# A change to a kernel

A Trainium2 kernel in raw Bass. Each change is traced through the code before it is run; then its result is given, and at the end why.

## The inputs

From the reference program:

~~~python
kernel_name = 'mk_xattn_seq_d4_seqx_r8_0d7540'
~~~

The reference program's inputs, by name, type and shape:

~~~text
x: float32 [8, 128, 128]
ctx_1024: float32 [8, 128, 128]
mask_BxS2_ff1: float32 [8, 128]
L0_xattn_wq: float32 [128, 128]
L0_xattn_wk: float32 [128, 128]
L0_xattn_wv: float32 [128, 128]
L0_xattn_wo: float32 [128, 128]
L0_xattn_bo: float32 [128]
L0_xattn_ln_gamma: float32 [128]
L0_xattn_ln_beta: float32 [128]
L1_xattn_wq: float32 [128, 1024]
L1_xattn_wk: float32 [128, 1024]
L1_xattn_wv: float32 [128, 1024]
L1_xattn_wo: float32 [1024, 128]
L1_xattn_norm_w: float32 [128]
L2_xattn_qkv_w: float32 [384, 128]
L2_xattn_sa_out_w: float32 [128, 128]
L2_xattn_sa_out_b: float32 [128]
L2_xattn_r_w1: float32 [128, 128]
L2_xattn_r_b1: float32 [128]
L2_xattn_r_w2: float32 [1, 128]
L2_xattn_r_b2: float32 [1]
L2_xattn_ca_in_w: float32 [384, 128]
L2_xattn_ca_in_b: float32 [384]
L2_xattn_ca_out_w: float32 [128, 128]
L2_xattn_ca_out_b: float32 [128]
L2_xattn_ff_w1: float32 [512, 128]
L2_xattn_ff_b1: float32 [512]
L2_xattn_ff_w2: float32 [128, 512]
L2_xattn_ff_b2: float32 [128]
L2_xattn_n1_g: float32 [128]
L2_xattn_n1_b: float32 [128]
L2_xattn_n2_g: float32 [128]
L2_xattn_n2_b: float32 [128]
L2_xattn_n3_g: float32 [128]
L2_xattn_n3_b: float32 [128]
L3_xattn_Wq: float32 [16, 128, 8]
L3_xattn_bq: float32 [16, 8]
L3_xattn_Wk: float32 [16, 128, 8]
L3_xattn_bk: float32 [16, 8]
L3_xattn_Wv: float32 [16, 128, 8]
L3_xattn_bv: float32 [16, 8]
L3_xattn_Wo: float32 [128, 128]
L3_xattn_bo: float32 [128]
L3_xattn_gamma: float32 [128]
L3_xattn_beta: float32 [128]
~~~

## The kernel

This version passes the check below. Parts that the changes do not touch are left out, as marked.

~~~python
from contextlib import ExitStack
import numpy as np
import concourse.bass as bass
from concourse import mybir
P = 128
B = 8
T = B * P
HALF = T // 2
PAIR = 2 * P
H = 16
E = 8
HD = 64
NT = H * HD // P
FF = 512
BLOCK = 64
G = 32
TWO = 96
ROW_SUM = E
N_ITEM = 4 * B
HOLE = 3 * B
F32 = mybir.dt.float32
BF16 = mybir.dt.bfloat16
ACT = mybir.ActivationFunctionType
ALU = mybir.AluOpType
AX = mybir.AxisListType
PAD = -1e10
NEG = -float(2 ** 30)
CAUSAL = -1e30
MATS = ["k0", "q0", "v0", "o0", "v1", "a1", "q2", "k2", "v2", "o2", "qc", "kc", "vc", "oc", "q3", "k3",
        "v3", "o3", "r1", "o1", "f1", "f2"]
WIDTH = {"a1": 2 * H * HD, "v1": H * HD, "o1": H * HD, "f1": FF, "f2": FF}
MAT_AT = {}
# ... lines 33 to 36 left out
N_MAT = _at
COLS = ["norm_w", "n1_g", "n1_b", "n2_g", "n2_b", "n3_g", "n3_b", "bq_c", "bk_c", "bq_3", "bk_3",
        "r_b1", "r_w2", "r_b2", "f_b0", "f_b1", "f_b2", "f_b3"]
BIAS_AT = COLS.index("bq_c")
ROWS = ["bo_0", "g_0", "b_0", "bo_2", "bv_c", "bo_c", "b_ff", "bv_3", "bo_3", "g_3", "b_3"]
def build(nc, xt_d, x_d, ctxt_d, mask_d, wmat_d, wcol_d, wrow_d, out_d):
    ctx = ExitStack()
    with ctx:
        def sb(name, shape, dt=F32):
            return ctx.enter_context(nc.sbuf_tensor(name, shape, dt))
        sems = {}
        def sem(name):
            if name not in sems:
                sems[name] = ctx.enter_context(nc.semaphore(name))
            return sems[name]
# ... lines 52 to 57 left out
        resid = sb("resid", [P, B, P])
        xn = sb("xn", [P, B, P])
        xnT = sb("xnT", [P, T])
        ctxT = sb("ctxT", [P, T])
        qT = sb("qT", [P, T])
        kT = sb("kT", [P, 2, T])
        qm = sb("qm", [P, 4, T])
# ... lines 65 to 95 left out
        identF = sb("identF", [P, P])
        identB = sb("identB", [P, P], BF16)
        causal = sb("causal", [P, 2, P], BF16)
        psum = ctx.enter_context(nc.psum_tensor("psum", [P, 8, 512], F32))
        km = (km0, km1)
        maskbc = xn[:, :, :].rearrange("p b t -> p (b t)")
        up = probs[:, 2, 0:HALF].bitcast(BF16).rearrange("p (b c) -> p b c", c=P)
        def bank(n, k=1):
            return psum[:, n, :] if k == 1 else psum[:, n:n + k, :].rearrange("p a n -> p (a n)")
        def mat(name):
            return wmat[:, MAT_AT[name][0]:MAT_AT[name][1]]
        def col(name):
            i = COLS.index(name)
            return wcol[:, i:i + 1]
        def row(name, n=1):
            i = ROWS.index(name)
            return wrow[:, i * P:(i + 1) * P].unsqueeze(1).broadcast_to([P, n, P])
        def tok(ap):
            return ap.rearrange("p (b t) -> p b t", t=P)
        def rg(j):
            return slice(G * j, G * j + G)
        def bt(b):
            return slice(b * P, b * P + P)
        class Layer:
            def __init__(self, n, at, w, scale, vall, k_in, v_in, bv=None, bias=None):
                self.n, self.at, self.scale, self.vall, self.bv = n, at, scale, vall, bv
                self.q, self.k, self.v, self.o = ("q" + w, "k" + w, "v" + w, "o" + w)
                self.k_in, self.v_in = k_in, v_in
                self.slot = at % 2
                self.bq = bcol[:, bias:bias + 1] if bias is not None else None
                self.bk = bcol[:, bias + 1:bias + 2] if bias is not None else None
            PER = dict(q_mm=(2, 2, 4, 4), q_out=(2, 2, 4, 4), k_mm=(2, 2, 2, 2), k_out=(2, 2, 2, 2),
                       v_mm=(2, 2, 2, 2), v_out=(2, 2, 2, 2), km0=(64, 64, 64, 64), km1=(64, 64, 64, 64),
                       qm0=(64, 64, 64, 64), qm1=(0, 0, 64, 64), qm2=(64, 64, 64, 64), qm3=(0, 0, 64, 64))
            def past(self, what, n):
                return sem(what), sum(self.PER[what][:self.at]) + n
        L0 = Layer("L0", 0, "0", E ** -0.5, vall, ctxT, ctxT)
        L2 = Layer("L2", 1, "2", P ** -0.5, vall, xnT, xnT)
        LC = Layer("LC", 2, "c", E ** -0.5, tok(mat("v1")), ctxT, ctxT, "bv_c", 0)
        L3 = Layer("L3", 3, "3", E ** -0.5, vall, ctxT, ctxT, "bv_3", 2)
        LAYERS = (L0, L2, LC, L3)
        def layer(n):
            return LAYERS[n // B]
        def at(s, lo, hi):
            n = s if s < HOLE else s - 1
            return n if lo <= n < hi and s != HOLE else None
        def before(s):
            return s - 1 if s <= HOLE else s - 2
        def probs_of(n, half):
            return probs[:, 2 * (n % 2) + half, :]
        def o_bank(n):
            return bank(6 + n % 2)
        def m_turned(n):
            return bank(3)[:, 0:P // 2].bitcast(BF16)
        def data_of_S(n):
            L, b = layer(n), n % B
            if L in (L0, L2):
                g = b // 4
                return [L.past("q_out", g + 1), L.past(f"km{g}", 64)] if b % 4 == 0 else []
            out = [L.past("q_out", b // 2 + 1)] if b % 2 == 0 else []
            return out + ([L.past(f"km{b // 4}", 64)] if b % 4 == 0 else [])
        def data_of_T(n):
            L, b = layer(n), n % B
            if L in (L0, L2):
                return [L.past(f"qm{b // 2}", 64)] if b % 4 == 0 else []
            return [L.past(f"qm{b // 2}", 64)] if b % 2 == 0 else []
        FREED = {(0, 1): [(sem("kaug_out"), 1)],
                 (10, 1): [(sem("xnT_T2"), 2)], (11, 0): [L2.past("k_out", 2), L2.past("q_out", 2)],
                 (11, 1): [L2.past("v_out", 2)],
# ... lines 165 to 167 left out
                 (19, 1): [L3.past("v_out", 2)], (20, 0): [L3.past("k_out", 2)]}
        def freed(n, half, what, count):
            FREED.setdefault((n, half), []).append((what, count))
        for _n in range(B):
# ... lines 172 to 175 left out
        for _p in range(4):
            freed(14 + 2 * _p, 1, sem("xnT_TC"), _p + 1)
            freed(15 + 2 * _p, 0, *LC.past("q_out", _p + 1))
        freed(22, 1, sem("xnT_TF"), 1)
        freed(23, 0, sem("h_out"), 4)
        freed(23, 1, sem("ff_read"), 1)
        for _p in range(1, 4):
            freed(22 + 2 * _p, 0, sem("h_out"), 4 * _p + 4)
            freed(22 + 2 * _p, 1, sem("ff_read"), _p + 1)
            if _p < 3:
                freed(23 + 2 * _p, 0, sem("xnT_T3"), _p + 1)
                freed(23 + 2 * _p, 1, *L3.past("q_out", _p + 1))
        freed(29, 0, sem("xnT_T3"), 4)
        freed(29, 1, *L3.past("q_out", 4))
        def S_ready(e, n, half):
            if half == 0:
                for what, count in data_of_S(n):
                    e.wait_ge(what, count)
            if n == B:
                e.wait_ge(L1("exp_done"), 2 * B - 1 + half)
            elif n > 0:
                e.wait_ge(sem("max_done"), 2 * n + half - 1)
            if half and n not in (0, B):
                e.wait_ge(sem("mT_read"), n)
            for what, count in FREED.get((n, half), []):
                e.wait_ge(what, count)
# ... lines 202 to 224 left out
        def pe_scores(e, n, half, m, mhalf):
            if n is not None:
                L, b = layer(n), n % B
                S_ready(e, n, half)
                for j in (2 * half, 2 * half + 1):
                    s_mm = e.matmul(bank(j), qT[rg(j), bt(b)], km[L.slot][rg(j), :, bt(b)], start=True,
                                    stop=L in (LC, L3), skip_group_check=True)
                if L in (LC, L3):
                    s_mm.then_inc(sem("S_mm"), 1)
            if m is not None:
                M, b = layer(m), m % B
                T_ready(e, m, mhalf)
                for a in range(2):
                    j = 2 * mhalf + a
                    e.matmul(bank(4 + a), kT[rg(j), M.slot, bt(b)], qm[rg(j), :, bt(b)], start=True, stop=False,
                             skip_group_check=True)
            if n is not None and L in (L0, L2):
                if n == 0 and half == 0:
                    e.wait_ge(sem("kaug_out"), 1)
                for a in range(2):
                    s_mm = S_more(e, n, half, a)
                if L is L0:
                    s_mm.then_inc(sem("S_mm"), 1)
            if m is not None and M in (L0, L2):
                for a in range(2):
                    T_more(e, m, mhalf, a)
            if n is not None and L is L2:
                for j in (2 * half, 2 * half + 1):
                    s_mm = e.matmul(bank(j), identB[:, :], causal[:, 0, :].unsqueeze(1).broadcast_to([P, 4, P]),
                                    start=False, stop=True, skip_group_check=True)
                s_mm.then_inc(sem("S_mm"), 1)
            if m is not None:
                if M is L2:
                    for a in range(2):
                        e.matmul(bank(4 + a), identB[:, :], causal[:, 1, :].unsqueeze(1).broadcast_to([P, 4, P]),
                                 start=False, stop=False, skip_group_check=True)
                e.wait_ge(sem("mT_read"), m + 1)
                for i in range(4):
                    for a in range(2):
                        j = 2 * mhalf + a
                        mm = e.matmul(bank(4 + a)[:, bt(i)], sel[rg(j), i, :], mrow[rg(j), m % 2, :],
                                      start=False, stop=True, skip_group_check=True)
                mm.then_inc(sem("T_mm"), 1)
        def pe_mT(e, n):
            e.wait_ge(sem("split_done"), n + 1)
            e.transpose(m_turned(n), mp[:, n % 2, :], identB[:, :]).then_inc(sem("mT_mm"), 1)
# ... lines 271 to 286 left out
        def pe_back(e, n):
            e.wait_ge(sem("osum"), n + 1)
            for half in range(2):
                mm = e.transpose(o_bank(n)[:, bt(2 + half)], osum[:, n % 2, bt(half)], identF[:, :])
            mm.then_inc(sem("back_mm"), 1)
        def pe_onT(e, n):
            e.wait_ge(sem("onorm"), n + 1)
            e.transpose(o_bank(n)[:, 0:P], onorm[:, n % 2, :], identF[:, :]).then_inc(sem("onT_mm"), 1)
        def pe_z(e, n):
            e.wait_ge(sem("onT"), n + 1)
            e.matmul(o_bank(n)[:, P:2 * P], onT[:, n % 2, :], mat(layer(n).o),
                     start=True, stop=True).then_inc(sem("z_mm"), 1)
        def pe_attn(e, steps, lo, hi, even, odd):
            for s in steps:
                n, n1, n2 = at(s, lo, hi), at(s - 1, lo, hi), at(s - 2, lo, hi)
                n3, n4 = at(s - 3, lo, hi), at(s - 4, lo, hi)
                even(s)
                pe_scores(e, n, 0, n2, 1)
                if n3 is not None:
                    pe_back(e, n3)
                if n4 is not None:
                    pe_z(e, n4)
                if n1 is not None:
                    pe_mT(e, n1)
                odd(s)
                pe_scores(e, n, 1, n1, 0)
                if n3 is not None:
                    pe_onT(e, n3)
                if n2 is not None:
                    pe_V(e, n2)
        def act_mrow(e, n):
            e.wait_ge(sem("mT_mm"), n + 1)
            if n >= 2:
                e.wait_ge(sem("T_mm"), 2 * n - 2)
            e.copy(mrow[:, n % 2, :], m_turned(n)).then_inc(sem("mT_read"), 1)
        def act_exp(e, n, half):
            e.wait_ge(sem("T_mm"), 2 * n + half + 1)
            if n >= 2:
                e.wait_ge(sem("V_mm"), n - 1)
            e.activation(probs_of(n, half), bank(4, 2), ACT.Exp, scale=layer(n).scale)\
             .then_inc(sem("exp_done"), 1)
        def act_osum(e, n):
            e.wait_ge(sem("V_mm"), n + 1)
            if n >= 2:
                e.wait_ge(sem("back_mm"), n - 1)
            e.copy(osum[:, n % 2, :], o_bank(n)[:, 0:PAIR]).then_inc(sem("osum"), 1)
        def act_onT(e, n):
            e.wait_ge(sem("onT_mm"), n + 1)
            if n >= 2:
                e.wait_ge(sem("z_mm"), n - 1)
            e.copy(onT[:, n % 2, :], o_bank(n)[:, 0:P]).then_inc(sem("onT"), 1)
        def act_attn(e, steps, lo, hi, even, odd):
            for s in steps:
                n1, n2, n3 = at(s - 1, lo, hi), at(s - 2, lo, hi), at(s - 3, lo, hi)
                if n3 is not None:
                    act_osum(e, n3)
                even(s)
                if n2 is not None:
                    act_exp(e, n2, 1)
                if n1 is not None:
                    act_mrow(e, n1)
                odd(s)
                if n1 is not None:
                    act_exp(e, n1, 0)
                if n3 is not None:
                    act_onT(e, n3)
        def pool_v(e, n):
            L, b = layer(n), n % B
            e.wait_ge(*L.past("v_out", b // 4 + 1))
            if n >= 2:
                e.wait_ge(sem("V_mm"), n - 1)
            e.tensor_copy(
                vpad[:, n % 2, :, :].rearrange("p g (a c) -> p g a c", a=2)[:, :, :, 0:E],
                L.vall[:, b, :].rearrange("p (g a d) -> p g a d", a=2, d=E)).then_inc(sem("vpad_in"), 1)
# ... lines 361 to 377 left out
        def pool_attn(e, steps, lo, hi, extra):
            for s in steps:
                n, n1 = at(s, lo, hi), at(s - 1, lo, hi)
                if n1 is not None:
                    pool_v(e, n1)
                extra(s)
                if n is not None:
                    pool_split(e, n)
        def dve_max(e, n, half):
            e.wait_ge(sem("S_mm"), 2 * n + half + 1)
            if n >= 2 and half == 0:
                e.wait_ge(sem("split_done"), n - 1)
            e.tensor_reduce(maxs[:, n % 2, 8 * half:8 * half + 8],
                            bank(2 * half, 2).rearrange("p (h k) -> p h k", k=P), AX.X, ALU.max, negate=True)\
             .then_inc(sem("max_done"), 1)
        def dve_norm(e, n):
            o = o_bank(n)[:, PAIR:2 * PAIR].rearrange("p (h r) -> p h r", h=H)
            e.wait_ge(sem("back_mm"), n + 1)
            e.reciprocal(rsum[:, n % 2, :], o[:, :, ROW_SUM]).then_inc(sem("rsum"), 1)
            e.wait_ge(sem("rsum"), n + 1)
            if n >= 2:
                e.wait_ge(sem("onT_mm"), n - 1)
            e.tensor_tensor(onorm[:, n % 2, :].rearrange("p (h d) -> p h d", h=H), o[:, :, 0:E],
                            rsum[:, n % 2, :].unsqueeze(2).broadcast_to([P, H, E]), ALU.mult)\
             .then_inc(sem("onorm"), 1)
        def dve_z(e, n):
            L, b = layer(n), n % B
            e.wait_ge(sem("z_mm"), n + 1)
            e.wait_ge(sem(f"resid_{L.n}"), b // 4 + 1 if L in (L0, L2) else b // 2 + 1)
            e.tensor_tensor(x[:, b, :], o_bank(n)[:, P:2 * P], resid[:, b, :], ALU.add)\
             .then_inc(sem("z_read"), 1)
            dve_stats(e, L.n, b, sem("z_read"), n - b)
        def dve_stats(e, n, b, ready, past=0):
            e.wait_ge(ready, past + b + 1)
            e.bn_stats(stats6[:, b, :], x[:, b, :]).then_inc(sem(f"bn_{n}"), 1)
            e.wait_ge(sem(f"bn_{n}"), b + 1)
            e.bn_aggr(stats[:, b, :], stats6[:, b, :]).then_inc(sem(f"stats_{n}"), 1)
        def dve_attn(e, steps, lo, hi, even, odd):
            for s in steps:
                n, n3, n4 = at(s, lo, hi), at(s - 3, lo, hi), at(s - 4, lo, hi)
                even(s)
                if n is not None:
                    dve_max(e, n, 0)
                if n3 is not None:
                    dve_norm(e, n3)
                if n4 is not None:
                    dve_z(e, n4)
                odd(s)
                if n is not None:
                    dve_max(e, n, 1)
        def pool_resid(e, n, bias, b0, nb, ready, count):
            e.wait_ge(sem(ready), count)
            e.tensor_tensor(resid[:, b0:b0 + nb, :], x[:, b0:b0 + nb, :], row(bias, nb), ALU.add)\
             .then_inc(sem(f"resid_{n}"), 1)
        def pool_rstd(e, n, src, kind, eps, b0, nb):
            done = sem(f"rs_{n}")
            rs = rstd[:, b0:b0 + nb]
            count = 2 * (b0 // nb)
            e.wait_ge(sem(f"stats_{src}"), b0 + nb)
            if kind == "rms":
                e.wait_ge(sem(f"msq_{n}"), count + 2)
                var = meansq[:, b0:b0 + nb]
            else:
                var = stats[:, b0:b0 + nb, 1]
            e.tensor_scalar(rs, var, eps, None, ALU.add).then_inc(done, 1)
            e.wait_ge(done, count + 1)
            e.tensor_tensor(rs, rs, small[:, 0:1].broadcast_to([P, nb]), ALU.pow).then_inc(done, 1)
# ... lines 445 to 451 left out
        def dve_xn(e, n, kind, b0, nb):
            e.wait_ge(sem(f"rs_{n}"), 2 * (b0 // nb) + 2)
            for b in range(b0, b0 + nb):
                if kind == "rms":
                    e.tensor_scalar(xn[:, b, :], x[:, b, :], rstd[:, b:b + 1], None, ALU.mult)\
                     .then_inc(sem(f"xn_{n}"), 1)
                else:
                    e.tensor_scalar(xn[:, b, :], x[:, b, :], stats[:, b, 0:1], rstd[:, b:b + 1],
                                    ALU.subtract, ALU.mult).then_inc(sem(f"xn_{n}"), 1)
        def pe_turn(e, n, b0, nb, to, plain=False):
            if plain:
                e.wait_ge(sem("ff_read"), b0 // nb + 1)
            else:
                e.wait_ge(sem(f"xn_{n}"), b0 + nb)
            for b in range(nb):
                mm = e.transpose(bank(to)[:, bt(b)], (x if plain else xn)[:, b0 + b, :], identF[:, :])
            mm.then_inc(sem(f"turn_{n}"), 1)
        def act_turn(e, n, b0, nb, to, gain=None, bias=None):
            e.wait_ge(sem(f"turn_{n}"), b0 // nb + 1)
            e.activation(xnT[:, b0 * P:(b0 + nb) * P], bank(to)[:, 0:nb * P], ACT.Identity,
                         scale=col(gain) if gain else 1.0, bias=col(bias) if bias else 0.0)\
             .then_inc(sem(f"xnT_{n}"), 1)
        def pe_proj(e, L, name, b0, nb, to, c0=0):
            src = xnT if name == "q" else L.k_in
            for j in range(4):
                mm = e.matmul(bank(to)[rg(j), c0:c0 + nb * P], mat(L.q if name == "q" else L.k)[:, j::4],
                              src[:, b0 * P:(b0 + nb) * P], start=True, stop=True)
            mm.then_inc(sem(f"{name}_mm"), 1)
# ... lines 480 to 483 left out
        def act_proj(e, L, name, b0, nb, to, c0=0):
            e.wait_ge(*L.past(f"{name}_mm", b0 // nb + 1))
            out = qT if name == "q" else kT[:, L.slot, :]
            bias = L.bq if name == "q" else L.bk
            e.activation(out[:, b0 * P:(b0 + nb) * P], bank(to)[:, c0:c0 + nb * P], ACT.Identity,
                         bias=bias if bias is not None else 0.0).then_inc(sem(f"{name}_out"), 1)
        def act_v(e, L, g, to):
            e.wait_ge(*L.past("v_mm", g + 1))
            e.copy(L.vall[:, 4 * g:4 * g + 4, :], tok(bank(to))).then_inc(sem("v_out"), 1)
        def dve_v(e, L, g, to):
            e.wait_ge(*L.past("v_mm", g + 1))
            e.tensor_tensor(L.vall[:, 4 * g:4 * g + 4, :], tok(bank(to)), row(L.bv, 4), ALU.add)\
             .then_inc(sem("v_out"), 1)
        def dve_kept(e, name, g, src):
            out = qT if name == "q" else kT[:, L2.slot, :]
            e.tensor_tensor(
                out[:, g * HALF:(g + 1) * HALF].rearrange("p (b c t) -> p b c t", c=2, t=BLOCK),
                src.rearrange("p (b c t) -> p b c t", c=2, t=BLOCK),
                keep[:, :].unsqueeze(1).unsqueeze(3).broadcast_to([P, 4, 2, BLOCK]),
                ALU.mult).then_inc(sem(f"{name}_out"), 1)
        def send_rows(e, L, name, b0, nb, some=range(4)):
            e.wait_ge(*L.past(f"{name}_out", b0 // nb + 1))
            src = qT if name == "q" else kT[:, L.slot, :]
            to = qm if name == "q" else km[L.slot]
            cols = slice(b0 * P, (b0 + nb) * P)
            for i in some:
                e.dma_start(to[i::4, i, cols], src[i::4, cols]).then_inc(sem(f"{name}m{b0 // 4 if name == 'k' else b0 // 2}"), 16)
        u_of = (u_even, km0[:, :, :].rearrange("p i (c k) -> p (i c) k", k=PAIR))
        v1 = v1all
        pT = probs[:, 2:4, :]
# ... lines 514 to 517 left out
        a1 = mat("a1").rearrange("p (h n) -> p h n", n=P)
# ... lines 519 to 532 left out
        def v1_bank(c):
            return 4 + c % 4 if c < 4 else {4: 4, 5: 5, 6: 6, 7: 0}.get(c, 0 if c % 2 else 2)
# ... lines 535 to 598 left out
        def pe_zturn1(e, i):
            e.wait_ge(L1("z_out"), i + 1)
            for bb in range(2):
                mm = e.transpose(z1_bank(i)[:, bt(2 + bb)], z1[:, bt(bb)], identF[:, :])
            mm.then_inc(L1("zt_mm"), 1)
# ... lines 604 to 699 left out
        def dve_max1(e, b, half):
            e.wait_ge(L1("s_mm"), 2 * b + half + 1)
            if b == 0 and half == 0:
                e.wait_ge(sem("split_done"), B)
            e.tensor_reduce(maxs[:, b % 2, 8 * half:8 * half + 8],
                            bank(2 * half, 2).rearrange("p (h k) -> p h k", k=P), AX.X, ALU.max, negate=True)\
             .then_inc(L1("max_done"), 1)
# ... lines 707 to 737 left out
                if b + 1 < B:
                    dve_max1(e, b + 1, 1)
                more(b, 2)
        hT = mat("a1").rearrange("p (w c t) -> p w c t", w=2, c=4)
        def pe_f1(e, p):
            e.wait_ge(sem("xnT_TF"), p + 1)
            for c in range(4):
                mm = e.matmul(bank(c // 2)[:, c % 2 * PAIR:(c % 2 + 1) * PAIR], mat("f1")[:, bt(c)],
                              xnT[:, p * PAIR:(p + 1) * PAIR], start=True, stop=True)
                if c % 2:
                    mm.then_inc(sem("h_mm"), 1)
        def relu_act(e, p, c):
            e.wait_ge(sem("h_mm"), 2 * p + c // 2 + 1)
            e.activation(hT[:, p % 2, c, :], bank(c // 2)[:, c % 2 * PAIR:(c % 2 + 1) * PAIR], ACT.Relu,
                         bias=col(f"f_b{c}")).then_inc(sem("h_out"), 1)
        def pe_f2(e, p):
            e.wait_ge(sem("h_out"), 4 * p + 4)
            for b in range(2):
                for c in range(4):
                    mm = e.matmul(bank(2)[:, bt(b)], hT[:, p % 2, c, bt(b)], mat("f2")[:, bt(c)],
                                  start=(c == 0), stop=(c == 3))
            mm.then_inc(sem("f2_mm"), 1)
        def dve_ff(e, p):
            e.wait_ge(sem("f2_mm"), p + 1)
            e.wait_ge(sem("resid_FF"), p + 1)
            bs = slice(2 * p, 2 * p + 2)
            e.tensor_tensor(x[:, bs, :], tok(bank(2)[:, 0:PAIR]), resid[:, bs, :], ALU.add).then_inc(sem("ff_read"), 1)
        def free(e, s, odd):
            n = before(s + 1) if odd else before(s)
            e.wait_ge(sem("max_done"), 2 * n + 1 if odd else 2 * n + 2)
        block = ctx.enter_context(nc.Block())
        @block.sync
        def _(e):
            c0, c2, c3 = MAT_AT["v0"][0], MAT_AT["a1"][0], MAT_AT["q2"][0]
            e.dma_start(wmat[:, 0:c0], wmat_d[:, 0:c0]).then_inc(sem("in_w0"), 16)
            e.dma_start(ctxT[:, 0:HALF], ctxt_d[:, 0:HALF]).then_inc(sem("in_ctx0"), 16)
            e.dma_start(maskbc[:, 0:HALF], mask_d[0:HALF].partition_broadcast(P)).then_inc(sem("in_mask0"), 16)
            e.dma_start(ctxT[:, HALF:T], ctxt_d[:, HALF:T]).then_inc(sem("in_ctx1"), 16)
            e.dma_start(maskbc[:, HALF:T], mask_d[HALF:T].partition_broadcast(P)).then_inc(sem("in_mask1"), 16)
            e.wait_ge(sem("km0_zero"), 1)
            send_rows(e, L0, "k", 0, 4, (0, 1))
            e.wait_ge(sem("qm_zero"), 1)
            send_rows(e, L0, "q", 0, 4)
            send_rows(e, L0, "k", 4, 4)
            send_rows(e, L0, "q", 4, 4)
            e.dma_start(wcol[:, :], wcol_d).then_inc(sem("in_cols"), 16)
            e.dma_start(x[:, :, :], x_d).then_inc(sem("in_x"), 16)
            e.dma_start(wrow[:, :], wrow_d.partition_broadcast(P)).then_inc(sem("in_rows"), 16)
            e.dma_start(wmat[:, c2:c3], wmat_d[:, c2:c3]).then_inc(sem("in_a1"), 16)
            e.dma_start(wmat[:, c3:N_MAT], wmat_d[:, c3:N_MAT]).then_inc(sem("in_w2"), 16)
            r0 = MAT_AT["r1"][0]
            for j in range(4):
                e.dma_start(bcol[rg(j), :], wcol_d[j::4, BIAS_AT:BIAS_AT + 4]).then_inc(sem("in_bias"), 16)
                e.dma_start(r1p[rg(j), :], wmat_d[j::4, r0:r0 + P]).then_inc(sem("in_r1"), 16)
            e.wait_ge(sem("km1_zero"), 1)
            send_rows(e, L2, "k", 0, 4)
            send_rows(e, L2, "q", 0, 4)
            send_rows(e, L2, "k", 4, 4)
            send_rows(e, L2, "q", 4, 4)
            e.wait_ge(sem("km0_zero"), 5)
            send_rows(e, LC, "k", 0, 4)
            send_rows(e, LC, "k", 4, 4)
            send_rows(e, LC, "q", 0, 2)
            send_rows(e, LC, "q", 2, 2)
            send_rows(e, L3, "k", 0, 4)
            send_rows(e, LC, "q", 4, 2)
            send_rows(e, L3, "k", 4, 4)
            send_rows(e, LC, "q", 6, 2)
            for p in range(4):
                send_rows(e, L3, "q", 2 * p, 2)
            for b in range(B):
                e.wait_ge(sem("out_ready"), b // 2 + 1)
                e.dma_start(out_d[b], xn[:, b, :]).then_inc(sem("stored"), 16)
            e.wait_ge(sem("stored"), 16 * B)
        @block.gpsimd
        def _(e):
            p = sem("pre")
            e.memset(identF[:, :], 0.0).then_inc(p, 1)
            e.memset(identB[:, :], 0.0).then_inc(p, 1)
            e.wait_ge(p, 2)
            e.affine_select(out=identF[:, :], in_=identF[:, :], compare_op=ALU.not_equal, fill=1.0,
                            base=0, pattern=[[-1, P]], channel_multiplier=1).then_inc(sem("identF"), 1)
# ... lines 820 to 851 left out
            def extra2(s):
# ... lines 853 to 863 left out
                if 14 <= s <= 20 and s % 2 == 0:
                    b = s - 14
                    pool_resid(e, "LC", "bo_c", b, 2, "stats_L2", b + 2)
                if 21 <= s <= 27 and s % 2:
                    pool_rstd(e, "TF", "LC", "ln", 1e-5, s - 21, 2)
                if 22 <= s <= 28 and s % 2 == 0:
                    b = s - 22
                    pool_resid(e, "FF", "b_ff", b, 2, "stats_LC", b + 2)
                if 24 <= s <= 30 and s % 2 == 0:
                    pool_resid(e, "L3", "bo_3", s - 24, 2, "ff_read", (s - 24) // 2 + 1)
                if 30 <= s <= 36 and s % 2 == 0:
                    pool_rstd(e, "N3", "L3", "ln", 1e-5, s - 30, 2)
            pool_attn(e, range(8, 37), B, N_ITEM, extra2)
        @block.tensor
        def _(e):
            e.wait_ge(sem("identF"), 1)
            e.wait_ge(sem("in_mrows"), 16)
            e.transpose(bank(2)[:, 0:B], mrows[:, :], identF[0:B, 0:B]).then_inc(sem("mask_mm"), 1)
            e.wait_ge(sem("in_w0"), 16)
            e.wait_ge(sem("in_ctx0"), 16)
# ... lines 884 to 990 left out
            def even2(s):
# ... lines 992 to 1003 left out
                if 14 <= s <= 20 and s % 2 == 0:
                    free(e, s, 0)
                    pe_turn(e, "TC", s - 14, 2, 2)
                if 22 <= s <= 28 and s % 2 == 0:
                    free(e, s, 0)
                    pe_turn(e, "TF", s - 22, 2, 2)
                if 23 <= s <= 29 and s % 2:
                    free(e, s, 0)
                    pe_f2(e, (s - 23) // 2)
                if 24 <= s <= 30 and s % 2 == 0:
                    free(e, s, 0)
                    e.wait_ge(sem("xnT_T3"), (s - 24) // 2 + 1)
                    pe_proj(e, L3, "q", s - 24, 2, 2, PAIR)
            def odd2(s):
                if s == 10:
                    free(e, s, 1)
                    e.wait_ge(sem("xnT_T2"), 2)
                    pe_proj(e, L2, "k", 4, 4, 0)
                    pe_proj(e, L2, "q", 4, 4, 1)
                if s in (12, 13):
                    free(e, s, 1)
                    pe_proj(e, LC, "k", 4 * (s - 12), 4, 0)
                if s == 15:
                    free(e, s, 1)
                    pe_v(e, LC, 1, 0)
                if s in (17, 19):
                    free(e, s, 1)
                    pe_proj(e, L3, "k", 2 * (s - 17), 4, 0)
                if 14 <= s <= 20 and s % 2 == 0:
                    free(e, s, 1)
                    e.wait_ge(sem("xnT_TC"), (s - 14) // 2 + 1)
                    pe_proj(e, LC, "q", s - 14, 2, 0)
                if 22 <= s <= 28 and s % 2 == 0:
                    free(e, s, 1)
                    pe_f1(e, (s - 22) // 2)
                if 23 <= s <= 29 and s % 2:
                    free(e, s, 1)
                    pe_turn(e, "T3", s - 23, 2, 0, plain=True)
            pe_scores(e, B + 1, 0, None, 0)
            pe_zturn1(e, B // 2 - 1)
            pe_mT(e, B)
            pe_scores(e, B + 1, 1, B, 0)
            pe_attn(e, range(10, 37), B, N_ITEM, even2, odd2)
        @block.scalar
        def _(e):
            e.dma_start(mrows[:, :], mask_d.rearrange("(b t) -> b t", t=P)).then_inc(sem("in_mrows"), 16)
            e.dma_start(xnT[:, 0:HALF], xt_d[:, 0:HALF]).then_inc(sem("in_xT0"), 16)
            c0, c1, c2 = MAT_AT["v0"][0], MAT_AT["v1"][0], MAT_AT["a1"][0]
            e.dma_start(wmat[:, c0:c1], wmat_d[:, c0:c1]).then_inc(sem("in_v0"), 16)
            e.dma_start(wmat[:, c1:c2], wmat_d[:, c1:c2]).then_inc(sem("in_v1"), 16)
            e.dma_start(xnT[:, HALF:T], xt_d[:, HALF:T]).then_inc(sem("in_xT1"), 16)
# ... lines 1055 to 1108 left out
            e.wait_ge(sem("in_bias"), 64)
            def even2(s):
# ... lines 1111 to 1113 left out
                    act_v(e, L2, 1, 2)
                if 14 <= s <= 20 and s % 2 == 0:
                    act_turn(e, "TC", s - 14, 2, 2, "n2_g", "n2_b")
                if 22 <= s <= 28 and s % 2 == 0:
                    if s > 22:
                        e.wait_ge(*L3.past("q_mm", (s - 22) // 2))
                    act_turn(e, "TF", s - 22, 2, 2, "n3_g", "n3_b")
                if 24 <= s <= 30 and s % 2 == 0:
                    act_proj(e, L3, "q", s - 24, 2, 2, PAIR)
            def odd2(s):
                if s in (12, 13):
                    act_proj(e, LC, "k", 4 * (s - 12), 4, 0)
                if s in (17, 19):
                    act_proj(e, L3, "k", 2 * (s - 17), 4, 0)
                if 14 <= s <= 20 and s % 2 == 0:
                    act_proj(e, LC, "q", s - 14, 2, 0)
                if 22 <= s <= 28 and s % 2 == 0:
                    for c in range(4):
                        relu_act(e, (s - 22) // 2, c)
                if 23 <= s <= 29 and s % 2:
                    act_turn(e, "T3", s - 23, 2, 0)
            act_attn(e, range(9, 37), B, N_ITEM, even2, odd2)
        @block.vector
        def _(e):
            e.memset(km0[:, :, :], 0.0).then_inc(sem("km0_zero"), 1)
            e.memset(up[:, :, :], 0.0).then_inc(sem("up"), 1)
            def masked_k(g, to):
                e.wait_ge(*L0.past("k_mm", g + 1))
                e.wait_ge(sem(f"in_mask{g}"), 16)
                cols = slice(g * HALF, (g + 1) * HALF)
                e.tensor_tensor(kT[:, 0, cols], bank(to), maskbc[:, cols], ALU.mult).then_inc(sem("k_out"), 1)
# ... lines 1145 to 1163 left out
            e.wait_ge(sem("identF"), 1)
# ... lines 1165 to 1241 left out
            def even2(s):
# ... lines 1243 to 1245 left out
                    dve_v(e, LC, 0, 2)
                if s in (17, 19):
                    dve_v(e, L3, (s - 17) // 2, 2)
                if 23 <= s <= 29 and s % 2:
                    dve_ff(e, (s - 23) // 2)
            def output(b0):
                bs, n = slice(b0, b0 + 2), b0 // 2
                dve_xn(e, "N3", "ln", b0, 2)
                e.wait_ge(sem("xn_N3"), b0 + 2)
                e.tensor_tensor(xn[:, bs, :], xn[:, bs, :], row("g_3", 2), ALU.mult).then_inc(sem("aff3"), 1)
                e.wait_ge(sem("aff3"), n + 1)
                e.tensor_tensor(xn[:, bs, :], xn[:, bs, :], row("b_3", 2), ALU.add).then_inc(sem("out_ready"), 1)
            def odd2(s):
                if s == 9:
                    dve_xn(e, "T2", "ln", 4, 4)
                if s == 10:
                    for name, to in (("k", 0), ("q", 1)):
                        e.wait_ge(*L2.past(f"{name}_mm", 2))
                        dve_kept(e, name, 1, bank(to))
                if s == 15:
                    dve_v(e, LC, 1, 0)
                if 14 <= s <= 20 and s % 2 == 0:
                    pass
                if 31 <= s <= 37 and s % 2:
                    output(s - 31)
            def late(s):
                if 13 <= s <= 19 and s % 2:
                    dve_xn(e, "TC", "ln", s - 13, 2)
                if 21 <= s <= 27 and s % 2:
                    dve_xn(e, "TF", "ln", s - 21, 2)
            for s in range(9, 38):
                dve_attn(e, [s], B, N_ITEM, even2, odd2)
                late(s)
def kernel(**inputs):
# ... lines 1280 to 1304 left out
    cols = {
        "norm_w": a["L1_xattn_norm_w"], "bq_c": by_feature(cab[0:P]), "bk_c": by_feature(cab[P:2 * P]),
        "bq_3": by_feature(a["L3_xattn_bq"].reshape(P)), "bk_3": by_feature(a["L3_xattn_bk"].reshape(P)),
        "r_b1": a["L2_xattn_r_b1"], "r_w2": a["L2_xattn_r_w2"].reshape(P),
        "r_b2": np.broadcast_to(a["L2_xattn_r_b2"], (P,)),
        **{f"n{n}_{s}": a[f"L2_xattn_n{n}_{s}"] for n in (1, 2, 3) for s in "gb"},
# ... lines 1311 to 1330 left out
    for name, v in arrays.items():
        arr[f"in_{name}"] = np.ascontiguousarray(v)
        args.append(nc.dram_tensor(f"in_{name}", v.shape, F32, kind="ExternalInput").ap())
    args.append(nc.dram_tensor("out_x", (B, P, P), F32, kind="ExternalOutput").ap())
# ... lines 1335 to 1338 left out
~~~

## The check

Each version is built for the chip and then run in the instruction-level simulator with its race detector on. The run must end, and the outputs must be finite and agree with the reference within bounds. A version can fail by a data race, a semaphore race, a deadlock, NaN or inf, wrong values, a read of memory that it has not written, or a refusal by the build. The simulator fills memory that was never written with NaN and refuses most reads of bytes that still belong to an earlier tile. The race detector takes semaphore waits and drains, with what follows from them, as order. Queue order serves between TensorE's matmuls and transposes, except in the row-tile case below; on another engine it does not order a compute instruction's write after an earlier compute instruction's read, whatever the distance. It also counts as data races, when nothing orders them, two engines on one PSUM bank and 32-partition quadrant, reads included; two matmuls from different row tiles of one tiling mode into one bank and quadrant; and two Pool instructions in which different Q7 cores both read or both write the same 16 partitions, the cores being counted from each operand's start partition. A wait on an engine's compute instruction covers its earlier compute instructions. Most reads of SBUF or PSUM bytes last written under another tensor's name are refused, padding included.

## Change 1, to the kernel above

~~~diff
--- before.py
+++ after.py
@@ -17,7 +17,6 @@
 TWO = 96
 ROW_SUM = E
 N_ITEM = 4 * B
-HOLE = 3 * B
 F32 = mybir.dt.float32
 BF16 = mybir.dt.bfloat16
 ACT = mybir.ActivationFunctionType
@@ -124,7 +123,7 @@
                 self.slot = at % 2
                 self.bq = bcol[:, bias:bias + 1] if bias is not None else None
                 self.bk = bcol[:, bias + 1:bias + 2] if bias is not None else None
-            PER = dict(q_mm=(2, 2, 4, 4), q_out=(2, 2, 4, 4), k_mm=(2, 2, 2, 2), k_out=(2, 2, 2, 2),
+            PER = dict(q_mm=(2, 2, 4, 8), q_out=(2, 2, 4, 8), k_mm=(2, 2, 2, 2), k_out=(2, 2, 2, 2),
                        v_mm=(2, 2, 2, 2), v_out=(2, 2, 2, 2), km0=(64, 64, 64, 64), km1=(64, 64, 64, 64),
                        qm0=(64, 64, 64, 64), qm1=(0, 0, 64, 64), qm2=(64, 64, 64, 64), qm3=(0, 0, 64, 64))
             def past(self, what, n):
@@ -137,10 +136,7 @@
         def layer(n):
             return LAYERS[n // B]
         def at(s, lo, hi):
-            n = s if s < HOLE else s - 1
-            return n if lo <= n < hi and s != HOLE else None
-        def before(s):
-            return s - 1 if s <= HOLE else s - 2
+            return s if lo <= s < hi else None
         def probs_of(n, half):
             return probs[:, 2 * (n % 2) + half, :]
         def o_bank(n):
@@ -152,12 +148,17 @@
             if L in (L0, L2):
                 g = b // 4
                 return [L.past("q_out", g + 1), L.past(f"km{g}", 64)] if b % 4 == 0 else []
-            out = [L.past("q_out", b // 2 + 1)] if b % 2 == 0 else []
+            if L is L3:
+                out = [L.past("q_out", b + 1)]
+            else:
+                out = [L.past("q_out", b // 2 + 1)] if b % 2 == 0 else []
             return out + ([L.past(f"km{b // 4}", 64)] if b % 4 == 0 else [])
         def data_of_T(n):
             L, b = layer(n), n % B
             if L in (L0, L2):
                 return [L.past(f"qm{b // 2}", 64)] if b % 4 == 0 else []
+            if L is L3:
+                return [L.past(f"qm{b // 2}", 64 * (b % 2) + 64)]
             return [L.past(f"qm{b // 2}", 64)] if b % 2 == 0 else []
         FREED = {(0, 1): [(sem("kaug_out"), 1)],
                  (10, 1): [(sem("xnT_T2"), 2)], (11, 0): [L2.past("k_out", 2), L2.past("q_out", 2)],
@@ -176,17 +177,13 @@
         for _p in range(4):
             freed(14 + 2 * _p, 1, sem("xnT_TC"), _p + 1)
             freed(15 + 2 * _p, 0, *LC.past("q_out", _p + 1))
-        freed(22, 1, sem("xnT_TF"), 1)
-        freed(23, 0, sem("h_out"), 4)
-        freed(23, 1, sem("ff_read"), 1)
-        for _p in range(1, 4):
-            freed(22 + 2 * _p, 0, sem("h_out"), 4 * _p + 4)
-            freed(22 + 2 * _p, 1, sem("ff_read"), _p + 1)
-            if _p < 3:
-                freed(23 + 2 * _p, 0, sem("xnT_T3"), _p + 1)
-                freed(23 + 2 * _p, 1, *L3.past("q_out", _p + 1))
-        freed(29, 0, sem("xnT_T3"), 4)
-        freed(29, 1, *L3.past("q_out", 4))
+        for _b in range(B):
+            freed(21 + _b, 1, sem("xnT_TF"), _b + 1)
+            freed(22 + _b, 0, sem("h_act"), 2 * _b + 2)
+            freed(22 + _b, 0, sem("h_dve"), 2 * _b + 2)
+            freed(22 + _b, 1, sem("ff_read"), _b + 1)
+            freed(23 + _b, 0, sem("xnT_T3"), _b + 1)
+            freed(23 + _b, 1, *L3.past("q_out", _b + 1))
         def S_ready(e, n, half):
             if half == 0:
                 for what, count in data_of_S(n):
@@ -300,18 +297,18 @@
             for s in steps:
                 n, n1, n2 = at(s, lo, hi), at(s - 1, lo, hi), at(s - 2, lo, hi)
                 n3, n4 = at(s - 3, lo, hi), at(s - 4, lo, hi)
+                pe_scores(e, n, 0, n2, 1)
+                if n1 is not None:
+                    pe_mT(e, n1)
                 even(s)
-                pe_scores(e, n, 0, n2, 1)
                 if n3 is not None:
                     pe_back(e, n3)
                 if n4 is not None:
                     pe_z(e, n4)
-                if n1 is not None:
-                    pe_mT(e, n1)
-                odd(s)
                 pe_scores(e, n, 1, n1, 0)
                 if n3 is not None:
                     pe_onT(e, n3)
+                odd(s)
                 if n2 is not None:
                     pe_V(e, n2)
         def act_mrow(e, n):
@@ -340,14 +337,14 @@
                 n1, n2, n3 = at(s - 1, lo, hi), at(s - 2, lo, hi), at(s - 3, lo, hi)
                 if n3 is not None:
                     act_osum(e, n3)
-                even(s)
                 if n2 is not None:
                     act_exp(e, n2, 1)
                 if n1 is not None:
                     act_mrow(e, n1)
-                odd(s)
+                even(s)
                 if n1 is not None:
                     act_exp(e, n1, 0)
+                odd(s)
                 if n3 is not None:
                     act_onT(e, n3)
         def pool_v(e, n):
@@ -403,7 +400,7 @@
         def dve_z(e, n):
             L, b = layer(n), n % B
             e.wait_ge(sem("z_mm"), n + 1)
-            e.wait_ge(sem(f"resid_{L.n}"), b // 4 + 1 if L in (L0, L2) else b // 2 + 1)
+            e.wait_ge(sem(f"resid_{L.n}"), {L0: b // 4, L2: b // 4, LC: b // 2, L3: b}[L] + 1)
             e.tensor_tensor(x[:, b, :], o_bank(n)[:, P:2 * P], resid[:, b, :], ALU.add)\
              .then_inc(sem("z_read"), 1)
             dve_stats(e, L.n, b, sem("z_read"), n - b)
@@ -415,16 +412,16 @@
         def dve_attn(e, steps, lo, hi, even, odd):
             for s in steps:
                 n, n3, n4 = at(s, lo, hi), at(s - 3, lo, hi), at(s - 4, lo, hi)
-                even(s)
                 if n is not None:
                     dve_max(e, n, 0)
+                even(s)
                 if n3 is not None:
                     dve_norm(e, n3)
                 if n4 is not None:
                     dve_z(e, n4)
-                odd(s)
                 if n is not None:
                     dve_max(e, n, 1)
+                odd(s)
         def pool_resid(e, n, bias, b0, nb, ready, count):
             e.wait_ge(sem(ready), count)
             e.tensor_tensor(resid[:, b0:b0 + nb, :], x[:, b0:b0 + nb, :], row(bias, nb), ALU.add)\
@@ -738,32 +735,33 @@
                 if b + 1 < B:
                     dve_max1(e, b + 1, 1)
                 more(b, 2)
-        hT = mat("a1").rearrange("p (w c t) -> p w c t", w=2, c=4)
-        def pe_f1(e, p):
-            e.wait_ge(sem("xnT_TF"), p + 1)
+        hT = mat("a1")[:, 0:2 * FF].rearrange("p (w c t) -> p w c t", w=2, c=4)
+        def pe_f1(e, b):
+            e.wait_ge(sem("xnT_TF"), b + 1)
             for c in range(4):
-                mm = e.matmul(bank(c // 2)[:, c % 2 * PAIR:(c % 2 + 1) * PAIR], mat("f1")[:, bt(c)],
-                              xnT[:, p * PAIR:(p + 1) * PAIR], start=True, stop=True)
-                if c % 2:
-                    mm.then_inc(sem("h_mm"), 1)
-        def relu_act(e, p, c):
-            e.wait_ge(sem("h_mm"), 2 * p + c // 2 + 1)
-            e.activation(hT[:, p % 2, c, :], bank(c // 2)[:, c % 2 * PAIR:(c % 2 + 1) * PAIR], ACT.Relu,
-                         bias=col(f"f_b{c}")).then_inc(sem("h_out"), 1)
-        def pe_f2(e, p):
-            e.wait_ge(sem("h_out"), 4 * p + 4)
-            for b in range(2):
-                for c in range(4):
-                    mm = e.matmul(bank(2)[:, bt(b)], hT[:, p % 2, c, bt(b)], mat("f2")[:, bt(c)],
-                                  start=(c == 0), stop=(c == 3))
+                mm = e.matmul(bank(0)[:, bt(c)], mat("f1")[:, bt(c)], xnT[:, bt(b)], start=True, stop=True)
+            mm.then_inc(sem("h_mm"), 1)
+        def act_relu(e, b, c):
+            e.wait_ge(sem("h_mm"), b + 1)
+            e.activation(hT[:, b % 2, c, :], bank(0)[:, bt(c)], ACT.Relu, bias=col(f"f_b{c}"))\
+             .then_inc(sem("h_act"), 1)
+        def dve_relu(e, b, c):
+            e.wait_ge(sem("h_mm"), b + 1)
+            e.tensor_scalar(hT[:, b % 2, c, :], bank(0)[:, bt(c)], col(f"f_b{c}"), 0.0, ALU.add, ALU.max)\
+             .then_inc(sem("h_dve"), 1)
+        def pe_f2(e, b):
+            e.wait_ge(sem("h_act"), 2 * b + 2)
+            e.wait_ge(sem("h_dve"), 2 * b + 2)
+            for c in range(4):
+                mm = e.matmul(bank(2)[:, P:2 * P], hT[:, b % 2, c, :], mat("f2")[:, bt(c)],
+                              start=(c == 0), stop=(c == 3))
             mm.then_inc(sem("f2_mm"), 1)
-        def dve_ff(e, p):
-            e.wait_ge(sem("f2_mm"), p + 1)
-            e.wait_ge(sem("resid_FF"), p + 1)
-            bs = slice(2 * p, 2 * p + 2)
-            e.tensor_tensor(x[:, bs, :], tok(bank(2)[:, 0:PAIR]), resid[:, bs, :], ALU.add).then_inc(sem("ff_read"), 1)
+        def dve_ff(e, b):
+            e.wait_ge(sem("f2_mm"), b + 1)
+            e.wait_ge(sem("resid_FF"), b + 1)
+            e.tensor_tensor(x[:, b, :], bank(2)[:, P:2 * P], resid[:, b, :], ALU.add).then_inc(sem("ff_read"), 1)
         def free(e, s, odd):
-            n = before(s + 1) if odd else before(s)
+            n = s if odd else s - 1
             e.wait_ge(sem("max_done"), 2 * n + 1 if odd else 2 * n + 2)
         block = ctx.enter_context(nc.Block())
         @block.sync
@@ -803,8 +801,8 @@
             send_rows(e, LC, "q", 4, 2)
             send_rows(e, L3, "k", 4, 4)
             send_rows(e, LC, "q", 6, 2)
-            for p in range(4):
-                send_rows(e, L3, "q", 2 * p, 2)
+            for b in range(B):
+                send_rows(e, L3, "q", b, 1)
             for b in range(B):
                 e.wait_ge(sem("out_ready"), b // 2 + 1)
                 e.dma_start(out_d[b], xn[:, b, :]).then_inc(sem("stored"), 16)
@@ -864,16 +862,15 @@
                 if 14 <= s <= 20 and s % 2 == 0:
                     b = s - 14
                     pool_resid(e, "LC", "bo_c", b, 2, "stats_L2", b + 2)
-                if 21 <= s <= 27 and s % 2:
-                    pool_rstd(e, "TF", "LC", "ln", 1e-5, s - 21, 2)
-                if 22 <= s <= 28 and s % 2 == 0:
-                    b = s - 22
-                    pool_resid(e, "FF", "b_ff", b, 2, "stats_LC", b + 2)
-                if 24 <= s <= 30 and s % 2 == 0:
-                    pool_resid(e, "L3", "bo_3", s - 24, 2, "ff_read", (s - 24) // 2 + 1)
-                if 30 <= s <= 36 and s % 2 == 0:
-                    pool_rstd(e, "N3", "L3", "ln", 1e-5, s - 30, 2)
-            pool_attn(e, range(8, 37), B, N_ITEM, extra2)
+                if 21 <= s <= 28:
+                    pool_resid(e, "FF", "b_ff", s - 21, 1, "stats_LC", s - 20)
+                if 23 <= s <= 30:
+                    pool_resid(e, "L3", "bo_3", s - 23, 1, "ff_read", s - 22)
+                if 20 <= s <= 27:
+                    pool_rstd(e, "TF", "LC", "ln", 1e-5, s - 20, 1)
+                if 29 <= s <= 35 and s % 2:
+                    pool_rstd(e, "N3", "L3", "ln", 1e-5, s - 29, 2)
+            pool_attn(e, range(8, 36), B, N_ITEM, extra2)
         @block.tensor
         def _(e):
             e.wait_ge(sem("identF"), 1)
@@ -1004,16 +1001,15 @@
                 if 14 <= s <= 20 and s % 2 == 0:
                     free(e, s, 0)
                     pe_turn(e, "TC", s - 14, 2, 2)
-                if 22 <= s <= 28 and s % 2 == 0:
+                if 21 <= s <= 30:
                     free(e, s, 0)
-                    pe_turn(e, "TF", s - 22, 2, 2)
-                if 23 <= s <= 29 and s % 2:
-                    free(e, s, 0)
-                    pe_f2(e, (s - 23) // 2)
-                if 24 <= s <= 30 and s % 2 == 0:
-                    free(e, s, 0)
-                    e.wait_ge(sem("xnT_T3"), (s - 24) // 2 + 1)
-                    pe_proj(e, L3, "q", s - 24, 2, 2, PAIR)
+                if 21 <= s <= 28:
+                    pe_turn(e, "TF", s - 21, 1, 2)
+                if 23 <= s <= 30:
+                    e.wait_ge(sem("xnT_T3"), s - 22)
+                    pe_proj(e, L3, "q", s - 23, 1, 2, PAIR)
+                if 22 <= s <= 29:
+                    pe_f2(e, s - 22)
             def odd2(s):
                 if s == 10:
                     free(e, s, 1)
@@ -1033,17 +1029,17 @@
                     free(e, s, 1)
                     e.wait_ge(sem("xnT_TC"), (s - 14) // 2 + 1)
                     pe_proj(e, LC, "q", s - 14, 2, 0)
-                if 22 <= s <= 28 and s % 2 == 0:
+                if 21 <= s <= 29:
                     free(e, s, 1)
-                    pe_f1(e, (s - 22) // 2)
-                if 23 <= s <= 29 and s % 2:
-                    free(e, s, 1)
-                    pe_turn(e, "T3", s - 23, 2, 0, plain=True)
+                if 21 <= s <= 28:
+                    pe_f1(e, s - 21)
+                if 22 <= s <= 29:
+                    pe_turn(e, "T3", s - 22, 1, 1, plain=True)
             pe_scores(e, B + 1, 0, None, 0)
             pe_zturn1(e, B // 2 - 1)
             pe_mT(e, B)
             pe_scores(e, B + 1, 1, B, 0)
-            pe_attn(e, range(10, 37), B, N_ITEM, even2, odd2)
+            pe_attn(e, range(10, 36), B, N_ITEM, even2, odd2)
         @block.scalar
         def _(e):
             e.dma_start(mrows[:, :], mask_d.rearrange("(b t) -> b t", t=P)).then_inc(sem("in_mrows"), 16)
@@ -1114,12 +1110,10 @@
                     act_v(e, L2, 1, 2)
                 if 14 <= s <= 20 and s % 2 == 0:
                     act_turn(e, "TC", s - 14, 2, 2, "n2_g", "n2_b")
-                if 22 <= s <= 28 and s % 2 == 0:
-                    if s > 22:
-                        e.wait_ge(*L3.past("q_mm", (s - 22) // 2))
-                    act_turn(e, "TF", s - 22, 2, 2, "n3_g", "n3_b")
-                if 24 <= s <= 30 and s % 2 == 0:
-                    act_proj(e, L3, "q", s - 24, 2, 2, PAIR)
+                if 21 <= s <= 28:
+                    act_turn(e, "TF", s - 21, 1, 2, "n3_g", "n3_b")
+                if 23 <= s <= 30:
+                    act_proj(e, L3, "q", s - 23, 1, 2, PAIR)
             def odd2(s):
                 if s in (12, 13):
                     act_proj(e, LC, "k", 4 * (s - 12), 4, 0)
@@ -1127,12 +1121,12 @@
                     act_proj(e, L3, "k", 2 * (s - 17), 4, 0)
                 if 14 <= s <= 20 and s % 2 == 0:
                     act_proj(e, LC, "q", s - 14, 2, 0)
-                if 22 <= s <= 28 and s % 2 == 0:
-                    for c in range(4):
-                        relu_act(e, (s - 22) // 2, c)
-                if 23 <= s <= 29 and s % 2:
-                    act_turn(e, "T3", s - 23, 2, 0)
-            act_attn(e, range(9, 37), B, N_ITEM, even2, odd2)
+                if 21 <= s <= 28:
+                    for c in (0, 1):
+                        act_relu(e, s - 21, c)
+                if 22 <= s <= 29:
+                    act_turn(e, "T3", s - 22, 1, 1)
+            act_attn(e, range(9, 36), B, N_ITEM, even2, odd2)
         @block.vector
         def _(e):
             e.memset(km0[:, :, :], 0.0).then_inc(sem("km0_zero"), 1)
@@ -1246,8 +1240,8 @@
                     dve_v(e, LC, 0, 2)
                 if s in (17, 19):
                     dve_v(e, L3, (s - 17) // 2, 2)
-                if 23 <= s <= 29 and s % 2:
-                    dve_ff(e, (s - 23) // 2)
+                if 22 <= s <= 29:
+                    dve_ff(e, s - 22)
             def output(b0):
                 bs, n = slice(b0, b0 + 2), b0 // 2
                 dve_xn(e, "N3", "ln", b0, 2)
@@ -1264,16 +1258,17 @@
                         dve_kept(e, name, 1, bank(to))
                 if s == 15:
                     dve_v(e, LC, 1, 0)
-                if 14 <= s <= 20 and s % 2 == 0:
-                    pass
-                if 31 <= s <= 37 and s % 2:
-                    output(s - 31)
+                if 21 <= s <= 28:
+                    for c in (2, 3):
+                        dve_relu(e, s - 21, c)
+                if 30 <= s <= 36 and s % 2 == 0:
+                    output(s - 30)
             def late(s):
                 if 13 <= s <= 19 and s % 2:
                     dve_xn(e, "TC", "ln", s - 13, 2)
-                if 21 <= s <= 27 and s % 2:
-                    dve_xn(e, "TF", "ln", s - 21, 2)
-            for s in range(9, 38):
+                if 20 <= s <= 27:
+                    dve_xn(e, "TF", "ln", s - 20, 1)
+            for s in range(9, 37):
                 dve_attn(e, [s], B, N_ITEM, even2, odd2)
                 late(s)
 def kernel(**inputs):
~~~

### Trace

1. Hunks in order.
- `HOLE`, `before` go; `at` becomes `return s if lo <= s < hi`.
- `PER` gives `q_mm` and `q_out` 8 for L3.
- `data_of_S`/`data_of_T` take per-item counts for L3.
- FREED for items 21 and up is rewritten per item: `xnT_TF`, `h_act`, `h_dve`, `ff_read`, `xnT_T3`, `q_out`.
- `pe_attn`: scores half 0 and `pe_mT` precede `even`; `odd` follows half 1 and `pe_onT`.
- `act_attn`, `dve_attn`: `even` and `odd` move later.
- `dve_z`: L3 residual count is b+1.
- `hT` takes 2*FF columns; `pe_f1` writes one bank, 0; relu is split into `act_relu` (c 0,1) and `dve_relu` (c 2,3); `pe_f2` writes bank 2 columns 128:256; `dve_ff` reads them.
- `free` is rewritten without the hole.
- Sync sends L3 q rows one item at a time.
- Pool: FF and L3 residuals and TF rstd per item; N3 by pairs; the range ends at 36.
- Tensor `even2`/`odd2`: TF turn, L3 q projection and f2 in bank 2; f1 in bank 0, T3 turn in bank 1.
- Scalar: `act_turn` TF loses its `q_mm` wait; per-item projection, relu, T3.
- Vector: `dve_ff`, `dve_relu`, `output`, `late` per item; the range ends at 37.

2. Does the new timetable still make the data for L3 in time? LC item 16 gets `dve_z` at s=20. Pool at s=20 runs `pool_rstd(TF, ..., 0, 1)`, waiting `stats_LC` >= 1, and `late(20)` makes xn block 0. PE turns it at 21, f1 at 21, f2 at 22, T3 at 22, q projection at 23, and item 24 reads it at s=24. `data_of_S(24)` asks L3 `q_out` for 8+1=9: sum of (2,2,4) is 8, plus 1. That agrees. For item 31, the last: z of item 23 at s=27, turn at 28, f2 at 29, projection at 30, `q_out` 16. No cycle shows in this chain.

3. Row counts. `send_rows(e, L3, "q", b, 1)` waits past 8+b+1 and increments `qm{b//2}` by four times 16 = 64. Items 2p and 2p+1 give 128 together. `data_of_T` asks `64 * (b % 2) + 64`, so 64 then 128 over the past sum. Later items cannot fill that semaphore early, since each send follows in order on the queue; for b=0, a count of past+64 could be met partly by item 1's sends only if those are issued before item 0's land. The qm0 DMAs of item 1 wait `q_out` 10, from s=24, while the item-24 T wait is at s=25. So the b=0 wait at 64 can in principle be filled by increments of two transfers. This is a possible semaphore race, noted as second-rank because it comes at s=25.

4. `free` and FREED. Even: n=s-1, `max_done` >= 2s, which is both halves of item s-1, so bank 2 is read out before `even` writes it. Odd: 2s+1, half 0 of item s, so banks 0 and 1 are read out. For s=21: 42 and 43. FREED(22,0) waits `h_act` 2 and `h_dve` 2 before scores reuse bank 0; FREED(23,0) waits `xnT_T3` 1 for bank 1; FREED(22,1) waits `ff_read` 1 for bank 2. PE's score writes are covered.

5. Pool residuals. `pool_resid(FF)` at s=21 waits `stats_LC` >= 1, which follows `dve_z` of item 16 and its read of `resid[:, 0, :]`. L3's waits `ff_read` >= 1, after `dve_ff(0)` read it. `dve_z` for L3 waits b+1. Closed by those counts.

6. Who touches bank 0 after f1 at s=21? `pe_f1(e, 0)` issues four matmuls into `bank(0)[:, bt(c)]` and only the last does `.then_inc(sem("h_mm"), 1)`. `act_relu(0, 0)` waits `h_mm` >= 1 and reads bank 0 columns 0:128, then 128:256. `dve_relu(0, 2)` waits `h_mm` >= 1 and reads bank 0 columns 256:384, then 384:512. Both span all 128 partitions, so all four quadrants of the same bank.

7. Is there any order between those two reads? Before them ACT has run `act_exp(20, 0)`, waiting `T_mm` from PE; DVE has run `dve_max(21, 1)`, waiting `S_mm` >= 44. Both waits point to PE instructions before f1. `h_act` and `h_dve` are awaited only in `pe_f2` and FREED(22,0) to FREED(29,0), all on PE and later. `dve_relu` waits on no ACT semaphore, and `act_relu` on no DVE one that covers the relu. The Trainium skill's PSUM page counts ScalarE read with VectorE read on one bank and quadrant as a collision, at disjoint columns too. The reads are unordered, at s=21 and at every step to 28. This is a fault.

8. Bank 2 at s=22. PE: `pe_turn(TF, 1, 1, 2)` increments `turn_TF` to 2, then `pe_f2(0)` waits `h_act` 2 and `h_dve` 2, both from s=21, and writes bank 2 columns 128:256. ACT: `act_turn` waits `turn_TF` >= 2 and reads bank 2 columns 0:128. Neither waits for the other. The old `e.wait_ge(*L3.past("q_mm", ...))` before `act_turn` is removed. At s=23 `pe_proj` q, waiting only `xnT_T3` 1, also writes bank 2 beside ACT's turn read. `dve_ff` reads bank 2 on `f2_mm` while ACT may read it for `act_proj`. These are further unordered pairs of the same kind.

9. Bank 3 and `pe_mT`. It writes `m_turned(n1)` after half 0 of n and before `even`; half 1 of n waits `mT_read` >= n. ACT's `act_mrow(n1)` precedes `even(s)`, so the PE wait is met by an earlier ACT instruction. The chain closes with no cycle. `pool_split` is left out and is not relied on.

10. Operand legality. `dve_relu` takes PSUM in, SBUF out, a [P,1] bias and an immediate: one PSUM tensor input, legal. `hT` covers 1024 columns of `a1`, shaped 2x4x128, written by relu before `pe_f2` reads it.

11. Weighing: the order of steps holds and no deadlock shows before s=21. The first fault met, on every schedule, is the pair `act_relu`/`dve_relu` on bank 0, released by the same `h_mm` count; bank 2 at s=22 follows, and the `qm` count is only possible. The forecast is a reported data race through a PSUM bank conflict.

Verdict before the run: it fails with a data race (chance of passing: 3 in 100).

### Result

The version failed with a data race.

~~~text
PsumBankConflict: PSUM bank conflict (core 0): Activation READ(psum) and the earlier DVE READ(psum) both use PSUM bank 0, partitions 0-31, and nothing orders them: the earlier instruction is DVE instruction #312 and engine Activation is only synchronized with DVE instructions through #306.
Prior Instruction I-5604 : DVE TensorScalarPtr wait:S[h_mm]>=1 out=[dt.float32@wmat_set+1920:[[7296, 128], [1, 128]]] in=[dt.float32@psum_set+384:[[4096, 128], [1, 128]], dt.float32@wcol_set+17:[[18, 128], [1, 1]], 0] op0=AluOpType.add reverse0=False op1=AluOpType.max reverse1=False apply_transpose=False is_tensor_scalar_addr=False is_scalar_tensor_tensor=False is_tensor_tensor_scan=False negate_second_output=False  update:S[h_dve]++1
Current Instruction I-4688 : ACT Activation wait:S[h_mm]>=1 out=[dt.float32@wmat_set+1536:[[7296, 128], [1, 128]]] in=[dt.float32@psum_set:[[4096, 128], [1, 128]], dt.float32@wcol_set+14:[[18, 128], [1, 1]], 1, 0] func=ActivationFunctionType.Relu  update:S[h_act]++1
~~~

## Trying a fix

Step 7 found it: `act_relu(0, 0)` and `dve_relu(0, 2)`, both released by `h_mm` >= 1, read bank 0; Activation knows DVE only through #306, not #312. A repair needs separate banks per reader; the bank 2 overlaps and the `qm` count of steps 8 and 3 need mending too.

~~~diff
--- before.py
+++ after.py
@@ -740,13 +740,14 @@
             e.wait_ge(sem("xnT_TF"), b + 1)
             for c in range(4):
-                mm = e.matmul(bank(0)[:, bt(c)], mat("f1")[:, bt(c)], xnT[:, bt(b)], start=True, stop=True)
+                mm = e.matmul(bank(c // 2)[:, bt(1 + c % 2)], mat("f1")[:, bt(c)], xnT[:, bt(b)],
+                              start=True, stop=True)
             mm.then_inc(sem("h_mm"), 1)
         def act_relu(e, b, c):
             e.wait_ge(sem("h_mm"), b + 1)
-            e.activation(hT[:, b % 2, c, :], bank(0)[:, bt(c)], ACT.Relu, bias=col(f"f_b{c}"))\
+            e.activation(hT[:, b % 2, c, :], bank(0)[:, bt(1 + c % 2)], ACT.Relu, bias=col(f"f_b{c}"))\
              .then_inc(sem("h_act"), 1)
         def dve_relu(e, b, c):
             e.wait_ge(sem("h_mm"), b + 1)
-            e.tensor_scalar(hT[:, b % 2, c, :], bank(0)[:, bt(c)], col(f"f_b{c}"), 0.0, ALU.add, ALU.max)\
+            e.tensor_scalar(hT[:, b % 2, c, :], bank(1)[:, bt(1 + c % 2)], col(f"f_b{c}"), 0.0, ALU.add, ALU.max)\
              .then_inc(sem("h_dve"), 1)
         def pe_f2(e, b):
@@ -754,5 +755,5 @@
             e.wait_ge(sem("h_dve"), 2 * b + 2)
             for c in range(4):
-                mm = e.matmul(bank(2)[:, P:2 * P], hT[:, b % 2, c, :], mat("f2")[:, bt(c)],
+                mm = e.matmul(bank(3)[:, P:2 * P], hT[:, b % 2, c, :], mat("f2")[:, bt(c)],
                               start=(c == 0), stop=(c == 3))
             mm.then_inc(sem("f2_mm"), 1)
@@ -760,5 +761,5 @@
             e.wait_ge(sem("f2_mm"), b + 1)
             e.wait_ge(sem("resid_FF"), b + 1)
-            e.tensor_tensor(x[:, b, :], bank(2)[:, P:2 * P], resid[:, b, :], ALU.add).then_inc(sem("ff_read"), 1)
+            e.tensor_tensor(x[:, b, :], bank(3)[:, P:2 * P], resid[:, b, :], ALU.add).then_inc(sem("ff_read"), 1)
         def free(e, s, odd):
             n = s if odd else s - 1
@@ -803,4 +804,6 @@
             send_rows(e, LC, "q", 6, 2)
             for b in range(B):
+                if b % 2:
+                    e.wait_ge(*L3.past(f"qm{b // 2}", 64))
                 send_rows(e, L3, "q", b, 1)
             for b in range(B):
@@ -1010,4 +1013,5 @@
                     pe_proj(e, L3, "q", s - 23, 1, 2, PAIR)
                 if 22 <= s <= 29:
+                    e.wait_ge(sem("mT_read"), s)
                     pe_f2(e, s - 22)
             def odd2(s):
@@ -1032,8 +1036,8 @@
                 if 21 <= s <= 29:
                     free(e, s, 1)
+                if 22 <= s <= 29:
+                    pe_turn(e, "T3", s - 22, 1, 0, plain=True)
                 if 21 <= s <= 28:
                     pe_f1(e, s - 21)
-                if 22 <= s <= 29:
-                    pe_turn(e, "T3", s - 22, 1, 1, plain=True)
             pe_scores(e, B + 1, 0, None, 0)
             pe_zturn1(e, B // 2 - 1)
@@ -1112,4 +1116,6 @@
                     act_turn(e, "TC", s - 14, 2, 2, "n2_g", "n2_b")
                 if 21 <= s <= 28:
+                    if s >= 23:
+                        e.wait_ge(*L3.past("q_mm", s - 22))
                     act_turn(e, "TF", s - 21, 1, 2, "n3_g", "n3_b")
                 if 23 <= s <= 30:
@@ -1126,5 +1132,5 @@
                         act_relu(e, s - 21, c)
                 if 22 <= s <= 29:
-                    act_turn(e, "T3", s - 22, 1, 1)
+                    act_turn(e, "T3", s - 22, 1, 0)
             act_attn(e, range(9, 36), B, N_ITEM, even2, odd2)
         @block.vector
~~~

ACT now reads banks 0 and 2, DVE banks 1 and 3. `pe_turn` T3 precedes `pe_f1`, so `h_mm` covers both writers of bank 0; the `q_mm` wait does so for bank 2. `pe_f2` enters bank 3 only after `mT_read` reaches s, and each odd row send waits for the even one's 64. Every new wait points to earlier work, and FREED still covers the reads. Left-out lines, such as `T_ready`, carry the remaining risk. Chance of passing: 84 in 100.

The patched version passed the check.

The run confirms that the bank 0 conflict is gone and no other fault shows; the patched version was not run on a chip. The patch cures it with separate banks and real waits. "ACT now reads banks 0 and 2, DVE banks 1 and 3" holds for the feed-forward and L3 query work alone: `dve_max` reads banks 0 to 3, `act_mrow` bank 3. Given up are, among others, the overlap of the TF turn's read with the projection, and of paired row sends. No run tested the bank 2 and `qm` hunks alone. Two points of the try need correcting. The DVE instruction #312 in the message is `dve_relu(0, 3)`, which reads bank 0 columns 384:512, not `dve_relu(0, 2)`. And a repair does not need separate banks: a wait that orders the two engines' reads of bank 0 would also remove the conflict.

## Why change 1 failed

The deciding rule is in the Trainium skill's PSUM page and in the check: two engines may not touch one bank and quadrant unordered, reads and disjoint columns included. Before the change `relu_act` did every relu on ScalarE, so one engine alone read the `pe_f1` results. A chip would be harmed when the reads overlap: the page reports error 1004 and mostly wrong data for colliding readers.

The trace in hindsight. The forecast was right; steps 6 and 7 decided it. Step 1 lists `output` as per item, which is false: it still takes two blocks, on even s from 30 to 36. Step 3, "Later items cannot fill that semaphore early", is false: item 1 raises the same `qm0`, as the step then says itself. Step 8, "waiting only `xnT_T3` 1", is false: `free(e, s, 0)` at s=23 also waits `max_done` >= 46, though that does not order ACT's turn read. The failing run stopped at bank 0, so it reported neither the bank 2 conflicts nor the `qm` count. The patched version has neither: `pe_f2` and `dve_ff` use bank 3 behind `mT_read`, `act_turn` waits `q_mm` from s=23, and the sync queue waits for the even item's 64 before it sends the odd item's rows. Step 9 left `pool_split` open.

To carry over. When work on one PSUM bank is split between ScalarE and VectorE, look for a wait that orders any two of their accesses that share a 32-partition quadrant, since even reads of disjoint columns conflict; one semaphore that releases both gives no such order. Give each engine its own bank or its own quadrants, or order the two, then recheck what else uses those banks.
